# A change to a kernel

A Trainium2 kernel in raw Bass. Each change is traced through the code before it is run; then its result is given, and at the end why.

## The inputs

From the reference program:

~~~python
kernel_name = 'mk_decoder_preln_d1_seqx_r8_0b6122'
~~~

The reference program's inputs, by name, type and shape:

~~~text
x: float32 [4, 256, 128]
ctx_1024: float32 [4, 1601, 128]
L0_attn_P_q: float32 [16, 128, 64]
L0_attn_P_k: float32 [16, 128, 64]
L0_attn_P_v: float32 [16, 128, 64]
L0_attn_P_o: float32 [16, 128, 64]
L0_xattn_Wq: float32 [128, 1024]
L0_xattn_bq: float32 [1024]
L0_xattn_Wk: float32 [128, 1024]
L0_xattn_bk: float32 [1024]
L0_xattn_Wv: float32 [128, 1024]
L0_xattn_bv: float32 [1024]
L0_xattn_Wo: float32 [1024, 128]
L0_xattn_bo: float32 [128]
L0_xattn_ln_gamma: float32 [128]
L0_xattn_ln_beta: float32 [128]
L0_ffn_w_gate: int32 [384, 128]
L0_ffn_w_up: int32 [384, 128]
L0_ffn_w_down: int32 [128, 384]
~~~

## The kernel

This version passes the check below. Parts that the changes do not touch are left out, as marked.

~~~python
from contextlib import ExitStack
import concourse.bass as bass
from concourse import mybir
ALU = mybir.AluOpType
ACT = mybir.ActivationFunctionType
AX = mybir.AxisListType
F32 = mybir.dt.float32
F32R = mybir.dt.float32r
BF16 = mybir.dt.bfloat16
I32 = mybir.dt.int32
EPS = 1e-5
MASKED = -1e30
def decoder_layer(nc, x, ctx_t, pq_t, pk_t, pv, po, wq_t, bq_t, wk_t, bk_t, wv, bv, wo, bo, gamma, beta,
                  w_gate_t, w_up_t, w_down_t, out):
    B, SQ, D = x.shape
    SK = ctx_t.shape[2]
    DK, H = pq_t.shape[0], pq_t.shape[1]
    HV = wv.shape[1]
    P = 128
    QT = SQ // P
    NP = H // 2
    NC = HV // P
    KT = -(-SK // P)
    KL = SK - (KT - 1) * P
    CH = 4
    CW = SK // CH
    CL = SK - (CH - 1) * CW
    SKP = SK + SK % 2
    HID = w_gate_t.shape[1]
    HT = HID // P
    TEMP = 1.0 / float(DK) ** 0.5
    SHARP = float(DK) ** 0.5
    NU = H * QT
    NJ = NP * QT
    TG = -(-KT // 4)
    N_REST = 10
    NV = KT * 2
    with ExitStack() as ctx:
        def sb(name, shape, dt=F32):
            return ctx.enter_context(nc.sbuf_tensor(name, shape, dt))
        def pb(name, shape):
            return ctx.enter_context(nc.psum_tensor(name, shape, F32))
        def sem(name):
            return ctx.enter_context(nc.semaphore(name))
# ... lines 45 to 51 left out
        qbias = sb("qbias", [P, H])
        ub = sb("ub", [P, H])
        t0 = sb("t0", [P, H])
        bqs = sb("bqs", [DK, H])
        bks = sb("bks", [DK, H])
        bqk = sb("bqk", [DK, H])
        ones64 = sb("ones64", [DK, P])
        bv_c = sb("bv_c", [P, NC])
        bo_in = sb("bo_in", [P, D])
        bo_all = sb("bo_all", [P, D])
        gamma_all = sb("gamma_all", [P, D])
        beta_all = sb("beta_all", [P, D])
        gate_w = sb("gate_w", [P, HID])
        up_w = sb("up_w", [P, HID])
# ... lines 66 to 69 left out
        nhalf = sb("nhalf", [P, QT])
        x_in = sb("x_in", [P, QT, D])
        x1 = sb("x1", [P, QT, D])
        x2 = sb("x2", [P, QT, D])
        xn = [sb(f"xn{k}", [P, QT, D]) for k in range(3)]
        xt = [sb(f"xt{k}", [P, SQ]) for k in range(3)]
        spare = sb("spare", [P, 1])
        stats = sb("stats", [P, QT, 6])
        mv = sb("mv", [P, QT, 2])
        var = sb("var", [P, QT])
        rstd = sb("rstd", [P, QT])
# ... lines 81 to 106 left out
        rwide = sb("rwide", [P, 2, DK])
        o_self = probs[:, :, 0:HV]
        probs_t = sb("probs_t", [P, 2, 2, KT, P])
        rt = sb("rt", [P, P])
        attn_t = sb("attn_t", [P, NP, SQ])
        y = sb("y", [P, QT, D])
        h_e = sb("h_e", [P, HT, SQ])
        h_act = sb("h_act", [P, HT, SQ])
        fin = sb("fin", [P, QT, D])
        stage = vals[:, :, :].rearrange("p k v -> p (k v)")
        st_pq, st_pk, st_wq, st_wk = (
            stage[0:DK, i * H * D:(i + 1) * H * D].rearrange("p (h d) -> p h d", h=H) for i in range(4))
# ... lines 119 to 124 left out
        ps_t = [pb("ps_t0", [P, 512]), pb("ps_t1", [P, 512])]
        ps_o = pb("ps_o", [P, 512])
        ps_m = pb("ps_m", [P, 512])
        w_self = sem("w_self")
        w_cross = sem("w_cross")
        w_in = sem("w_in")
        x_got = sem("x_got")
        ctx_got = sem("ctx_got")
        out_put = sem("out_put")
        consts = sem("consts")
        fold_mm = sem("fold_mm")
        fold_cp = sem("fold_cp")
        prep = sem("prep")
        dve_step = sem("dve_step")
        wvhi_done = sem("wvhi_done")
# ... lines 140 to 143 left out
        var_done = sem("var_done")
        rstd_done = sem("rstd_done")
        xn_done = [sem(f"xn_done{k}") for k in range(3)]
# ... lines 147 to 179 left out
        sig_done = sem("sig_done")
        hact_done = sem("hact_done")
        down_mm = sem("down_mm")
        fin_done = sem("fin_done")
        block = ctx.enter_context(nc.Block())
        PRE_STEPS, BATCH_STEPS, TAIL_STEPS = 1, 151, 19
        NX = 3
        AV_CUT = (KT + 1) // 2
        def batches(eng, body, tail):
            body(0, False)
            with eng.Fori(1, B) as b:
                body(b, True)
            tail(B - 1)
        @block.sync
        def _(sp):
            def load(s, dst, src):
                sp.dma_start(dst, src).then_inc(s, 16)
            def load_x(b):
                sp.dma_start(x_in[:, :, :], x[b].rearrange("(t p) d -> p t d", p=P)).then_inc(x_got, 16)
            def load_ctx(b):
                sp.dma_start(ctx_raw[:, 0:SK], ctx_t[b]).then_inc(ctx_got, 16)
            load_x(0)
            load(w_self, st_pq, pq_t)
            load(w_self, st_pk, pk_t)
            load(w_cross, st_wq, wq_t)
            load(w_cross, st_wk, wk_t)
            load(w_cross, bqs[:, :], bq_t)
            load(w_cross, bks[:, :], bk_t)
            load(w_cross, w_wv, wv)
            load_ctx(0)
            rest = [
                (w_pv[:, :], pv), (w_po[:, :, :], po.rearrange("(c p) d -> p c d", p=P)),
                (w_wo[:, :, :], wo.rearrange("(c p) d -> p c d", p=P)),
                (bv_c[:, :], bv), (bo_in[:, :], bo.partition_broadcast(P)),
                (gamma_all[:, :], gamma.partition_broadcast(P)), (beta_all[:, :], beta.partition_broadcast(P)),
                (gate_int, w_gate_t), (up_int, w_up_t), (down_int, w_down_t.rearrange("(c p) d -> p c d", p=P)),
            ]
            assert len(rest) == N_REST
            for dst, src in rest:
                load(w_in, dst, src)
            with sp.Fori(1, B) as b:
                sp.wait_ge(x1_done, b)
                load_x(b)
                sp.wait_ge(ctxlo_done, b)
                load_ctx(b)
        @block.gpsimd
        def _(pool):
            pool.memset(ident[:, :], 0.0).then_inc(consts, 1)
            pool.memset(mask_b[:, :], 0.0).then_inc(consts, 1)
            pool.memset(nhalf[:, :], -0.5)
            pool.memset(ones64[:, :], 1.0)
            pool.memset(ctx_raw[:, SK:SKP], 0.0)
            pool.wait_ge(consts, 2)
            pool.affine_select(out=ident[:, :], in_=ident[:, :], compare_op=ALU.not_equal, fill=1.0, base=0,
                               pattern=[[-1, P]], channel_multiplier=1).then_inc(consts, 1)
            pool.affine_select(out=mask_b[:, :], in_=mask_b[:, :], compare_op=ALU.is_ge, fill=MASKED, base=P,
                               pattern=[[-1, SQ]], channel_multiplier=1).then_inc(consts, 1)
            pool.wait_ge(consts, 4)
            pool.tensor_copy(ident_b[:, :], ident[:, :]).then_inc(consts, 1)
            with pool.Fori(0, 4 * B) as k:
                pool.wait_ge(var_done, k + 1)
                pool.tensor_tensor(rstd[:, :], var[:, :], nhalf[:, :], ALU.pow).then_inc(rstd_done, 1)
        @block.tensor
        def _(pe):
            pe.wait_ge(consts, 5)
            for g in range(8):
                pe.wait_ge(w_self if g < 4 else w_cross, 32 if g < 4 else 80)
                wa, wb = (st_pq, st_pk) if g < 4 else (st_wq, st_wk)
                for j in range(4):
                    h = 4 * (g % 4) + j
                    if g >= 4 and j == 0:
                        pe.wait_ge(fold_cp, g - 3)
                    mm = pe.matmul(ps_s[:, g % 4, j * D:(j + 1) * D], wa[:, h, :], wb[:, h, :], start=True, stop=True)
                mm.then_inc(fold_mm, 1)
            for h in range(H):
                pe.matmul(ps_t[0][:, h:h + 1], st_wk[:, h, :], bqs[:, h:h + 1], start=True, stop=True)
                mm = pe.matmul(ps_t[1][:, h:h + 1], st_wq[:, h, :], bks[:, h:h + 1], start=True, stop=True)
            mm.then_inc(fold_mm, 1)
            pe.wait_ge(prep, 1)
            pe.matmul(ps_o[:, 0:H], ones64[:, :], bqk[:, :], start=True, stop=True).then_inc(fold_mm, 1)
            pe.wait_ge(prep, 3)
            pe.wait_ge(w_in, 16 * N_REST)
            for c in range(NC):
                mm = pe.matmul(ps_m[:, 0:D], bv_wide[:, c, :], w_wo[:, c, :], start=(c == 0), stop=(c == NC - 1))
            mm.then_inc(fold_mm, 1)
            pe.wait_ge(fold_cp, 12)
            pe.wait_ge(wvhi_done, 1)
            def transpose_rows(k, b):
                pe.wait_ge(xn_done[k], b + 1)
                for t in range(QT):
                    mm = pe.transpose(ps_m[:, t * P:(t + 1) * P], xn[k][:, t, :], ident[:, :])
                mm.then_inc(xt_mm[k], 1)
            def project_out(b):
                pe.wait_ge(attn_done, b * NJ + NJ)
                for t in range(QT):
                    for c in range(NP):
                        mm = pe.matmul(ps_o[:, t * P:(t + 1) * P], attn_t[:, c, t * P:(t + 1) * P], w_wo[:, c, :],
                                       start=(c == 0), stop=(c == NP - 1))
                mm.then_inc(y_mm, 1)
            def gate_up(b, c):
                if c == 0:
                    pe.wait_ge(xt_cp[2], b + 1)
                else:
                    pe.wait_ge(hact_done, b * HT + c)
                pe.matmul(ps_o[:, 0:SQ], gate_w[:, c * P:(c + 1) * P], xt[2][:, :], start=True, stop=True)
                pe.matmul(ps_o[:, SQ:2 * SQ], up_w[:, c * P:(c + 1) * P], xt[2][:, :], start=True,
                          stop=True).then_inc(ffn_mm, 1)
            def down(b):
                pe.wait_ge(hact_done, b * HT + HT)
                for t in range(QT):
                    for c in range(HT):
                        mm = pe.matmul(ps_o[:, t * P:(t + 1) * P], h_act[:, c, t * P:(t + 1) * P], down_w[:, c, :],
                                       start=(c == 0), stop=(c == HT - 1))
                mm.then_inc(down_mm, 1)
            def tail(b):
                project_out(b)
# ... lines 296 to 299 left out
            def body(b, follows):
                v_next = [0]
                def values(n):
                    for k in range(v_next[0], v_next[0] + n):
                        i, half = k // 2, k % 2
                        rows = P if i < KT - 1 else KL
                        keys, cols = slice(i * P, i * P + rows), slice(half * 512, half * 512 + 512)
                        if k == 0:
                            pe.wait_ge(ctxhi_done, b + 1)
                            pe.wait_ge(ctxlo_done, b + 1)
                        if k >= 2:
                            pe.wait_ge(v_cp, b * NV + (k - 1))
                        dst = ps_s[0:rows, 2 + k % 2, :]
                        pe.matmul(dst, ctx_hi[:, keys], wv_hi[:, cols], start=True, stop=False)
                        pe.matmul(dst, ctx_hi[:, keys], wv_lo[:, cols], start=False, stop=False)
                        pe.matmul(dst, ctx_lo[:, keys], wv_hi[:, cols], start=False, stop=True).then_inc(v_mm, 1)
                    v_next[0] += n
# ... lines 317 to 329 left out
                for h in range(H):
# ... lines 331 to 341 left out
                    pe.matmul(bank[:, P:P + SQ], q[:, P:SQ], xt[0][:, :], start=True, stop=False)
                    pe.matmul(bank[:, P:P + SQ], ident_b[:, :], mask_b[:, :], start=False,
                              stop=True).then_inc(logit_mm, 1)
                    if follows and h == 5:
                        transpose_rows(2, b - 1)
                    if follows and h in (7, 9, 11):
                        gate_up(b - 1, (h - 7) // 2)
                    if follows and h == 14:
                        down(b - 1)
                def self_values(t):
                    if t == 0:
                        pe.wait_ge(qs_cp, b * NP + NP)
                    else:
                        pe.wait_ge(os_done, b * QT + t)
                    for n in range(2):
                        mm = pe.matmul(ps_t[n][:, :], xt[0][:, t * P:(t + 1) * P], w_pv[:, n * 512:(n + 1) * 512],
                                       start=True, stop=True)
                    mm.then_inc(vs_mm, 1)
                def turn_self(t):
                    pe.wait_ge(os_done, b * QT + (t + 1))
                    if t == 0:
                        pe.wait_ge(es_done, b * H + H)
                    for c in range(NC):
                        mm = pe.transpose(ps_s[:, c // 4, (c % 4) * P:(c % 4 + 1) * P],
                                          o_self[:, t, c * P:(c + 1) * P], ident[:, :])
                    mm.then_inc(ot_mm, 1)
                def project_self(t):
                    pe.wait_ge(ot_cp, b * QT + (t + 1))
                    if t == 0 and follows:
                        pe.wait_ge(fin_done, b)
                    for c in range(NC):
                        mm = pe.matmul(ps_o[:, t * P:(t + 1) * P], o_self_t[:, c, :], w_po[:, c, :],
                                       start=(c == 0), stop=(c == NC - 1))
                    mm.then_inc(ys_mm, 1)
                self_values(0)
                values(2)
                turn_self(0)
                self_values(1)
                values(2)
                project_self(0)
                turn_self(1)
                values(2)
                project_self(1)
                values(4)
                transpose_rows(1, b)
                pe.wait_ge(xt_cp[1], b + 1)
                for t in range(QT):
                    mm = pe.matmul(ps_o[:, t * H:(t + 1) * H], xt[1][:, t * P:(t + 1) * P], ub[:, :],
                                   start=True, stop=True)
                mm.then_inc(t_mm, 1)
                def cross_q(p):
                    for a in range(2):
                        mm = pe.matmul(ps_m[:, a * SQ:(a + 1) * SQ], qk_cross[:, 2 * p + a, :], xt[1][:, :],
                                       start=True, stop=True)
                    mm.then_inc(q_mm, 1)
                def scores(u):
                    p, t, a = u // 4, u // 2 % 2, u % 2
                    at = a * SQ + t * P
                    hi, lo = q_hi[:, p % 2, at:at + P], q_lo[:, p % 2, at:at + P]
                    pe.wait_ge(qhi_done, b * NP + (p + 1))
                    pe.wait_ge(qlo_done, b * NP + (p + 1))
                    if u == 0:
                        pe.wait_ge(v_cp, b * NV + NV)
                    for c in range(CH):
                        if u > 0 and c != 1:
                            pe.wait_ge(exp_done, b * NU * NX + (NX * (u - 1) + max(c, 1)))
                        n = CW if c < CH - 1 else SKP - (CH - 1) * CW
                        keys, dst = slice(c * CW, c * CW + n), ps_s[:, c, 0:n]
                        pe.matmul(dst, hi, ctx_hi[:, keys], start=True, stop=False)
                        pe.matmul(dst, hi, ctx_lo[:, keys], start=False, stop=False)
                        pe.matmul(dst, lo, ctx_hi[:, keys], start=False, stop=True).then_inc(s_mm, 1)
                def transposes(u):
                    for g in range(TG):
                        if g < NX:
                            pe.wait_ge(exp_done, b * NU * NX + (NX * u + g + 1))
                        if u > 0 or g >= 2:
                            pe.wait_ge(pt_act if g % 2 == 0 else pt_dve, b * NU * 2 + (2 * u + g // 2))
                        for i in range(4 * g, min(4 * g + 4, KT)):
                            n = P if i < KT - 1 else KL
                            mm = pe.transpose(ps_t[g % 2][0:n, (i % 4) * P:(i % 4 + 1) * P],
                                              probs[:, u % 2, i * P:i * P + n], ident[:, :])
                        mm.then_inc(pt_mm, 1)
                def weigh(j, part):
                    p = j // QT
# ... lines 426 to 439 left out
                    if part == 1:
                        mm.then_inc(av_mm, 1)
                def turn_weights(j):
                    pe.wait_ge(rwide_done, b * NJ + (j + 1))
                    if j > 0:
                        pe.wait_ge(rt_cp, b * NJ + j)
                    pe.wait_ge(qlo_done, b * NP + min((2 * j + 2) // 4 + 1, NP))
                    pe.transpose(ps_m[:, 0:P], rwide[:, :, :].rearrange("p a k -> p (a k)"),
                                 ident[:, :]).then_inc(rt_mm, 1)
                cross_q(0)
                scores(0)
                for u in range(NU):
                    if u + 1 < NU:
                        scores(u + 1)
                    transposes(u)
                    if u >= 2:
                        weigh(u // 2 - 1, u % 2)
                        if u % 2 == 0:
                            turn_weights(u // 2 - 1)
                    if u % 4 == 1 and u // 4 + 1 < NP:
                        if u > 4:
# ... lines 461 to 465 left out
            batches(pe, body, tail)
        @block.scalar
        def _(act):
            act.wait_ge(w_cross, 80)
            act.activation(wv_hi[:, :], w_wv, ACT.Copy).then_inc(wvhi_done, 1)
            def copy_rows(k, b):
                act.wait_ge(xt_mm[k], b + 1)
                act.activation(xt[k][:, :], ps_m[:, 0:SQ], ACT.Copy).then_inc(xt_cp[k], 1)
            def gate_exp(b, c):
                act.wait_ge(ffn_mm, b * HT + (c + 1))
                act.activation(h_e[:, c, :], ps_o[:, 0:SQ], ACT.Exp, scale=-1.0).then_inc(sig_done, 1)
            def store(b):
                act.wait_ge(fin_done, b + 1)
                act.dma_start(out[b].rearrange("(t p) d -> p t d", p=P), fin[:, :, :]).then_inc(out_put, 16)
# ... lines 480 to 485 left out
            def body(b, follows):
                v_next = [0]
                def values(n):
                    for k in range(v_next[0], v_next[0] + n):
                        rows = P if k // 2 < KT - 1 else KL
                        act.wait_ge(v_mm, b * NV + (k + 1))
                        act.activation(vals[0:rows, k // 2, (k % 2) * 512:(k % 2 + 1) * 512],
                                       ps_s[0:rows, 2 + k % 2, :], ACT.Copy).then_inc(v_cp, 1)
                    v_next[0] += n
# ... lines 495 to 507 left out
                for h in range(H):
# ... lines 509 to 517 left out
                        ins = act.activation(es[:, h % 2, lo:lo + n], ps_s[:, h % 2, lo:lo + n], ACT.Exp,
                                             bias=nmx8[:, h, t:t + 1], scale=SHARP, accum_out=sums_s[:, t, h:h + 1])
                    ins.then_inc(es_done, 1)
                    if follows and h == 5:
                        copy_rows(2, b - 1)
                    if follows and h in (7, 9, 11):
                        gate_exp(b - 1, (h - 7) // 2)
                def copy_self(t):
                    act.wait_ge(ot_mm, b * QT + (t + 1))
                    if t > 0:
                        act.wait_ge(ys_mm, b * QT + t)
                    act.activation(o_self_t[:, :, :], ps_s[:, 0:2, :].rearrange("p b (c n) -> p (b c) n", n=P),
                                   ACT.Copy).then_inc(ot_cp, 1)
# ... lines 531 to 534 left out
                values(2)
                if follows:
                    store(b - 1)
                values(4)
                copy_rows(1, b)
                def cross_q_hi(p):
                    act.wait_ge(q_mm, b * NP + (p + 1))
                    for a in range(2):
                        ins = act.activation(q_hi[:, p % 2, a * SQ:(a + 1) * SQ], ps_m[:, a * SQ:(a + 1) * SQ],
                                             ACT.Identity, bias=qbias[:, 2 * p + a:2 * p + a + 1])
                    ins.then_inc(qhi_done, 1)
                def exps(u):
                    act.wait_ge(ebias_done, b * NU + (u + 1))
                    if u >= 2:
                        act.wait_ge(pt_mm, b * NU * TG + TG * (u - 1))
                    for k in range(NX):
                        c, n = (0, 2) if k == 0 else (k + 1, 1)
                        w = CW if c < CH - 1 else CL
                        act.activation(probs[:, u % 2, c * CW:c * CW + n * w].rearrange("p (c k) -> p c k", c=n),
                                       ps_s[:, c:c + n, 0:w], ACT.Exp, bias=ebias[:, u % 2:u % 2 + 1], scale=TEMP,
                                       accum_out=sums[:, u % 8, k:k + 1]).then_inc(exp_done, 1)
                def copy_group(u, g):
                    j, a = u // 2, u % 2
                    act.wait_ge(pt_mm, b * NU * TG + (TG * u + g + 1))
                    if g == 0 and j >= 2:
                        act.wait_ge(av_mm, b * NJ + (j - 1))
                    n = min(4, KT - 4 * g)
                    act.activation(probs_t[:, j % 2, a, 4 * g:4 * g + n, :],
                                   ps_t[0][:, 0:n * P].rearrange("p (i q) -> p i q", q=P),
                                   ACT.Copy).then_inc(pt_act, 1)
                def copy_weights(j):
                    act.wait_ge(rt_mm, b * NJ + (j + 1))
                    if j > 0:
                        act.wait_ge(attn_done, b * NJ + j)
                    act.activation(rt[:, :], ps_m[:, 0:P], ACT.Copy).then_inc(rt_cp, 1)
                cross_q_hi(0)
                exps(0)
                for u in range(NU):
                    copy_group(u, 0)
                    if u + 1 < NU:
# ... lines 575 to 585 left out
        def _(dve):
            steps, base = [0], [0]
            def then(ins):
                steps[0] += 1
                ins.then_inc(dve_step, 1)
                dve.wait_ge(dve_step, base[0] + steps[0])
            dve.wait_ge(w_self, 32)
            for g in range(4):
                dve.wait_ge(fold_mm, g + 1)
                dve.tensor_copy(qk_self[:, 4 * g:4 * g + 4, :],
                                ps_s[:, g, :].rearrange("p (h d) -> p h d", h=4)).then_inc(fold_cp, 1)
            dve.wait_ge(w_cross, 80)
            dve.tensor_tensor(bqk[:, :], bqs[:, :], bks[:, :], ALU.mult).then_inc(prep, 1)
            dve.wait_ge(wvhi_done, 1)
            dve.tensor_tensor(wv_lo[:, :], w_wv, wv_hi[:, :].bitcast(F32), ALU.subtract).then_inc(prep, 1)
            for g in range(4):
                dve.wait_ge(fold_mm, g + 5)
                dve.tensor_copy(qk_cross[:, 4 * g:4 * g + 4, :],
                                ps_s[:, g, :].rearrange("p (h d) -> p h d", h=4)).then_inc(fold_cp, 1)
            dve.wait_ge(w_in, 16 * N_REST)
            dve.tensor_copy(bv_wide, bv_c[:, :].unsqueeze(2).broadcast_to([P, NC, P])).then_inc(prep, 1)
            dve.tensor_scalar(gate_w[:, :], gate_int, 1.0 / 127.0, None, ALU.mult)
            dve.tensor_scalar(up_w[:, :], up_int, 1.0 / 127.0, None, ALU.mult)
            then(dve.tensor_scalar(down_w[:, :, :], down_int, 1.0 / 127.0, None, ALU.mult))
            dve.wait_ge(fold_mm, 9)
            dve.tensor_copy(qbias[:, :], ps_t[0][:, 0:H]).then_inc(fold_cp, 1)
            dve.tensor_copy(ub[:, :], ps_t[1][:, 0:H]).then_inc(fold_cp, 1)
            dve.wait_ge(fold_mm, 10)
            dve.tensor_copy(t0[:, :], ps_o[:, 0:H]).then_inc(fold_cp, 1)
            dve.wait_ge(fold_mm, 11)
            dve.tensor_tensor(bo_all[:, :], ps_m[:, 0:D], bo_in[:, :], ALU.add).then_inc(fold_cp, 1)
            assert steps[0] == PRE_STEPS
            def normalise(k, src, dst):
                for t in range(QT):
                    ins = dve.bn_stats(stats[:, t, :], src[:, t, :])
                then(ins)
                dve.memset(spare[:, :], 0.0)
                for t in range(QT):
                    ins = dve.bn_aggr(mv[:, t, :], stats[:, t, :])
                then(ins)
                dve.tensor_scalar(var[:, :], mv[:, :, 1], EPS, None, ALU.add).then_inc(var_done, 1)
                dve.wait_ge(rstd_done, k + 1)
                for t in range(QT):
                    ins = dve.tensor_scalar(dst[:, t, :], src[:, t, :], mv[:, t, 0:1], rstd[:, t:t + 1],
                                            ALU.subtract, ALU.mult)
                return ins
            def tail_rows(b, k):
                dve.wait_ge(y_mm, b + 1)
                for t in range(QT):
                    ins = dve.tensor_tensor(y[:, t, :], ps_o[:, t * P:(t + 1) * P], bo_all[:, :], ALU.add)
                then(ins)
                then(dve.tensor_tensor(y[:, :, :], y[:, :, :], xn[1][:, :, :], ALU.add))
                then(normalise(k, y, y))
                for t in range(QT):
                    ins = dve.tensor_tensor(y[:, t, :], y[:, t, :], gamma_all[:, :], ALU.mult)
                then(ins)
                for t in range(QT):
                    ins = dve.tensor_tensor(y[:, t, :], y[:, t, :], beta_all[:, :], ALU.add)
                then(ins)
                then(dve.tensor_tensor(x2[:, :, :], x1[:, :, :], y[:, :, :], ALU.add))
                normalise(k + 1, x2, xn[2]).then_inc(xn_done[2], 1)
            def tail_hidden(b, c):
                dve.wait_ge(sig_done, b * HT + (c + 1))
                then(dve.tensor_scalar(h_e[:, c, :], h_e[:, c, :], 1.0, None, ALU.add))
                then(dve.reciprocal(h_e[:, c, :], h_e[:, c, :]))
                then(dve.tensor_tensor(h_e[:, c, :], ps_o[:, 0:SQ], h_e[:, c, :], ALU.mult))
                dve.tensor_tensor(h_act[:, c, :], ps_o[:, SQ:2 * SQ], h_e[:, c, :], ALU.mult).then_inc(hact_done, 1)
            def tail_out(b):
                dve.wait_ge(down_mm, b + 1)
                dve.tensor_tensor(fin[:, :, :], ps_o[:, 0:SQ].rearrange("p (t d) -> p t d", d=D), x2[:, :, :],
                                  ALU.add).then_inc(fin_done, 1)
            def tail(b):
                steps[0] = BATCH_STEPS
                base[0] = PRE_STEPS + b * (BATCH_STEPS + TAIL_STEPS)
                tail_rows(b, 4 * b + 2)
                for c in range(HT):
                    tail_hidden(b, c)
                dve.wait_ge(out_put, b * 16)
                tail_out(b)
            def body(b, follows):
                if follows:
                    steps[0] = 0
                    base[0] = b * (BATCH_STEPS + TAIL_STEPS) + (PRE_STEPS - TAIL_STEPS)
                else:
                    steps[0] = 0
                    base[0] = PRE_STEPS
                k1 = 4 * b - 2 if follows else 0
                dve.wait_ge(x_got, b * 16 + 16)
                normalise(k1, x_in, xn[0]).then_inc(xn_done[0], 1)
                dve.wait_ge(ctxhi_done, b + 1)
                dve.tensor_tensor(ctx_lo[:, :], ctx_raw[:, :], ctx_hi[:, :].bitcast(F32),
                                  ALU.subtract).then_inc(ctxlo_done, 1)
                if follows:
                    tail_rows(b - 1, 4 * b - 1)
                def diagonal(h):
                    dve.wait_ge(es_done, b * H + (h + 1))
                    for t in range(QT):
                        ins = dve.scalar_tensor_tensor(out=junk[:, h % 2, t, :],
                                                       in0=es[:, h % 2, 2 * t * P:(2 * t + 1) * P],
                                                       scalar=1.0, in1=ident[:, :], op0=ALU.mult, op1=ALU.mult,
                                                       accum_out=diag_s[:, t, h:h + 1])
                    ins.then_inc(diag_done, 1)
                for h in range(H):
# ... lines 689 to 693 left out
                    then(ins)
                    dve.tensor_scalar(nmx8[:, h, :], nmx[:, h, :], SHARP, None, ALU.mult).then_inc(nmax_done, 1)
                    if h > 0:
                        diagonal(h - 1)
                    if follows and h in (8, 10, 12):
                        tail_hidden(b - 1, (h - 8) // 2)
                    if follows and h == 15:
                        tail_out(b - 1)
                diagonal(H - 1)
                then(dve.reciprocal(rsum_s[:, :, :], sums_s[:, :, :]))
                dve.wait_ge(diag_done, b * H + H)
# ... lines 705 to 709 left out
                        ins = dve.tensor_tensor(o_self[:, t, n * 512:(n + 1) * 512].rearrange("p (h k) -> p h k", k=DK),
                                                ps_t[n][:, :].rearrange("p (h k) -> p h k", k=DK), w, ALU.mult)
                    ins.then_inc(os_done, 1)
                dve.wait_ge(ys_mm, b * QT + QT)
                ins = dve.tensor_tensor(x1[:, :, :], ps_o[:, 0:SQ].rearrange("p (t d) -> p t d", d=D), x_in[:, :, :],
                                        ALU.add)
                ins.then_inc(x1_done, 1)
                dve.wait_ge(x1_done, b + 1)
                normalise(4 * b + 1, x1, xn[1]).then_inc(xn_done[1], 1)
                dve.wait_ge(t_mm, b + 1)
                for t in range(QT):
                    ins = dve.tensor_tensor(tterm[:, t, :], ps_o[:, t * H:(t + 1) * H], t0[:, :], ALU.add)
                then(ins)
                dve.tensor_scalar(tterm8[:, :, :], tterm[:, :, :], TEMP, None, ALU.mult).then_inc(t_done, 1)
                dve.wait_ge(t_done, b + 1)
                def cross_q_lo(p):
# ... lines 726 to 749 left out
                def copy_group(u, g):
                    j, a = u // 2, u % 2
                    dve.wait_ge(pt_mm, b * NU * TG + (TG * u + g + 1))
                    if g == 1 and j >= 2:
                        dve.wait_ge(av_mm, b * NJ + (j - 1))
                    n = min(4, KT - 4 * g)
                    rows = P if g < TG - 1 else KL
                    dve.tensor_copy(probs_t[0:rows, j % 2, a, 4 * g:4 * g + n, :],
                                    ps_t[1][0:rows, 0:n * P].rearrange("p (i q) -> p i q", q=P)).then_inc(pt_dve, 1)
# ... lines 759 to 766 left out
                def normal_out(j):
                    p, t = j // QT, j % QT
                    dve.wait_ge(rt_cp, b * NJ + (j + 1))
                    dve.wait_ge(av_mm, b * NJ + (j + 1))
                    dve.tensor_tensor(attn_t[:, p, t * P:(t + 1) * P], ps_o[:, 0:P], rt[:, :],
                                      ALU.mult).then_inc(attn_done, 1)
                cross_q_lo(0)
                maxima(0)
# ... lines 775 to 784 left out
                        cross_q_lo(u // 4 + 1)
                normal_out(NJ - 2)
                normal_out(NJ - 1)
                assert steps[0] == BATCH_STEPS + (TAIL_STEPS if follows else 0)
            batches(dve, body, tail)
def kernel(**inputs):
    import numpy as np
# ... lines 792 to 796 left out
    def by_head(w):
        return w.reshape(w.shape[0], -1, 64).transpose(2, 1, 0)
    laid = {
# ... lines 800 to 803 left out
        "pv": a["L0_attn_P_v"].transpose(1, 0, 2).reshape(128, -1),
        "po": a["L0_attn_P_o"].transpose(0, 2, 1).reshape(-1, 128),
        "wq_t": by_head(a["L0_xattn_Wq"]),
        "bq_t": a["L0_xattn_bq"].reshape(-1, 64).T,
        "wk_t": by_head(a["L0_xattn_Wk"]),
        "bk_t": a["L0_xattn_bk"].reshape(-1, 64).T,
        "wv": a["L0_xattn_Wv"],
        "bv": a["L0_xattn_bv"].reshape(-1, 128).T,
        "wo": a["L0_xattn_Wo"],
# ... lines 813 to 821 left out
    for name, v in laid.items():
        v = np.ascontiguousarray(v)
        arrays[f"in_{name}"] = v
        args.append(nc.dram_tensor(f"in_{name}", v.shape, mybir.dt.from_np(v.dtype), kind="ExternalInput").ap())
    out = nc.dram_tensor("out_x", a["x"].shape, F32, kind="ExternalOutput").ap()
# ... lines 827 to 830 left out
~~~

## The check

Each version is built for the chip and then run in the instruction-level simulator with its race detector on. The run must end, and the outputs must be finite and agree with the reference within bounds. A version can fail by a data race, a semaphore race, a deadlock, NaN or inf, wrong values, a read of memory that it has not written, or a refusal by the build. The simulator fills memory that was never written with NaN and refuses most reads of bytes that still belong to an earlier tile.

## Change 1, to the kernel above

~~~diff
--- before.py
+++ after.py
@@ -10,7 +10,7 @@
 I32 = mybir.dt.int32
 EPS = 1e-5
 MASKED = -1e30
-def decoder_layer(nc, x, ctx_t, pq_t, pk_t, pv, po, wq_t, bq_t, wk_t, bk_t, wv, bv, wo, bo, gamma, beta,
+def decoder_layer(nc, x, ctx_t, pq_t, pk_t, pv, po, wq_t, wk_t, wq, wk, bq, bk, wv, bv, wo, bo, gamma, beta,
                   w_gate_t, w_up_t, w_down_t, out):
     B, SQ, D = x.shape
     SK = ctx_t.shape[2]
@@ -52,10 +52,6 @@
         qbias = sb("qbias", [P, H])
         ub = sb("ub", [P, H])
         t0 = sb("t0", [P, H])
-        bqs = sb("bqs", [DK, H])
-        bks = sb("bks", [DK, H])
-        bqk = sb("bqk", [DK, H])
-        ones64 = sb("ones64", [DK, P])
         bv_c = sb("bv_c", [P, NC])
         bo_in = sb("bo_in", [P, D])
         bo_all = sb("bo_all", [P, D])
@@ -107,6 +103,8 @@
         rwide = sb("rwide", [P, 2, DK])
         o_self = probs[:, :, 0:HV]
         probs_t = sb("probs_t", [P, 2, 2, KT, P])
+        wide_wq, wide_wk, wide_bq, wide_bk = (
+            probs_t[:, :, :, :, :].rearrange("p j a i q -> p (j a i q)")[:, i * HV:(i + 1) * HV] for i in range(4))
         rt = sb("rt", [P, P])
         attn_t = sb("attn_t", [P, NP, SQ])
         y = sb("y", [P, QT, D])
@@ -125,14 +123,18 @@
         ps_t = [pb("ps_t0", [P, 512]), pb("ps_t1", [P, 512])]
         ps_o = pb("ps_o", [P, 512])
         ps_m = pb("ps_m", [P, 512])
+        ps_h = [ps_o, ps_m]
         w_self = sem("w_self")
         w_cross = sem("w_cross")
+        w_bias = sem("w_bias")
+        bias_mul = sem("bias_mul")
         w_in = sem("w_in")
         x_got = sem("x_got")
         ctx_got = sem("ctx_got")
         out_put = sem("out_put")
         consts = sem("consts")
         fold_mm = sem("fold_mm")
+        bias_done = sem("bias_done")
         fold_cp = sem("fold_cp")
         prep = sem("prep")
         dve_step = sem("dve_step")
@@ -182,7 +184,8 @@
         down_mm = sem("down_mm")
         fin_done = sem("fin_done")
         block = ctx.enter_context(nc.Block())
-        PRE_STEPS, BATCH_STEPS, TAIL_STEPS = 1, 151, 19
+        PRE_STEPS, BATCH_STEPS, TAIL_STEPS = 3, 151, 22
+        FIRST_STEPS = 2
         NX = 3
         AV_CUT = (KT + 1) // 2
         def batches(eng, body, tail):
@@ -203,8 +206,6 @@
             load(w_self, st_pk, pk_t)
             load(w_cross, st_wq, wq_t)
             load(w_cross, st_wk, wk_t)
-            load(w_cross, bqs[:, :], bq_t)
-            load(w_cross, bks[:, :], bk_t)
             load(w_cross, w_wv, wv)
             load_ctx(0)
             rest = [
@@ -217,6 +218,9 @@
             assert len(rest) == N_REST
             for dst, src in rest:
                 load(w_in, dst, src)
+            for dst, src in ((wide_wq, wq), (wide_wk, wk), (wide_bq, bq.partition_broadcast(P)),
+                             (wide_bk, bk.partition_broadcast(P))):
+                load(w_bias, dst, src)
             with sp.Fori(1, B) as b:
                 sp.wait_ge(x1_done, b)
                 load_x(b)
@@ -227,7 +231,6 @@
             pool.memset(ident[:, :], 0.0).then_inc(consts, 1)
             pool.memset(mask_b[:, :], 0.0).then_inc(consts, 1)
             pool.memset(nhalf[:, :], -0.5)
-            pool.memset(ones64[:, :], 1.0)
             pool.memset(ctx_raw[:, SK:SKP], 0.0)
             pool.wait_ge(consts, 2)
             pool.affine_select(out=ident[:, :], in_=ident[:, :], compare_op=ALU.not_equal, fill=1.0, base=0,
@@ -236,14 +239,21 @@
                                pattern=[[-1, SQ]], channel_multiplier=1).then_inc(consts, 1)
             pool.wait_ge(consts, 4)
             pool.tensor_copy(ident_b[:, :], ident[:, :]).then_inc(consts, 1)
-            with pool.Fori(0, 4 * B) as k:
+            pool.wait_ge(var_done, 1)
+            pool.tensor_tensor(rstd[:, :], var[:, :], nhalf[:, :], ALU.pow).then_inc(rstd_done, 1)
+            pool.wait_ge(w_bias, 64)
+            pool.tensor_tensor(wide_wk, wide_wk, wide_bq, ALU.mult).then_inc(bias_mul, 1)
+            pool.tensor_tensor(wide_wq, wide_wq, wide_bk, ALU.mult).then_inc(bias_mul, 1)
+            pool.wait_ge(bias_mul, 2)
+            pool.tensor_tensor(wide_bq, wide_bq, wide_bk, ALU.mult).then_inc(bias_mul, 1)
+            with pool.Fori(1, 4 * B) as k:
                 pool.wait_ge(var_done, k + 1)
                 pool.tensor_tensor(rstd[:, :], var[:, :], nhalf[:, :], ALU.pow).then_inc(rstd_done, 1)
         @block.tensor
         def _(pe):
             pe.wait_ge(consts, 5)
             for g in range(8):
-                pe.wait_ge(w_self if g < 4 else w_cross, 32 if g < 4 else 80)
+                pe.wait_ge(w_self if g < 4 else w_cross, 32 if g < 4 else 48)
                 wa, wb = (st_pq, st_pk) if g < 4 else (st_wq, st_wk)
                 for j in range(4):
                     h = 4 * (g % 4) + j
@@ -251,18 +261,12 @@
                         pe.wait_ge(fold_cp, g - 3)
                     mm = pe.matmul(ps_s[:, g % 4, j * D:(j + 1) * D], wa[:, h, :], wb[:, h, :], start=True, stop=True)
                 mm.then_inc(fold_mm, 1)
-            for h in range(H):
-                pe.matmul(ps_t[0][:, h:h + 1], st_wk[:, h, :], bqs[:, h:h + 1], start=True, stop=True)
-                mm = pe.matmul(ps_t[1][:, h:h + 1], st_wq[:, h, :], bks[:, h:h + 1], start=True, stop=True)
-            mm.then_inc(fold_mm, 1)
-            pe.wait_ge(prep, 1)
-            pe.matmul(ps_o[:, 0:H], ones64[:, :], bqk[:, :], start=True, stop=True).then_inc(fold_mm, 1)
-            pe.wait_ge(prep, 3)
+            pe.wait_ge(prep, 2)
             pe.wait_ge(w_in, 16 * N_REST)
             for c in range(NC):
                 mm = pe.matmul(ps_m[:, 0:D], bv_wide[:, c, :], w_wo[:, c, :], start=(c == 0), stop=(c == NC - 1))
             mm.then_inc(fold_mm, 1)
-            pe.wait_ge(fold_cp, 12)
+            pe.wait_ge(fold_cp, 9)
             pe.wait_ge(wvhi_done, 1)
             def transpose_rows(k, b):
                 pe.wait_ge(xn_done[k], b + 1)
@@ -277,12 +281,13 @@
                                        start=(c == 0), stop=(c == NP - 1))
                 mm.then_inc(y_mm, 1)
             def gate_up(b, c):
+                bank = ps_h[c % 2]
                 if c == 0:
                     pe.wait_ge(xt_cp[2], b + 1)
-                else:
-                    pe.wait_ge(hact_done, b * HT + c)
-                pe.matmul(ps_o[:, 0:SQ], gate_w[:, c * P:(c + 1) * P], xt[2][:, :], start=True, stop=True)
-                pe.matmul(ps_o[:, SQ:2 * SQ], up_w[:, c * P:(c + 1) * P], xt[2][:, :], start=True,
+                if c >= 2:
+                    pe.wait_ge(hact_done, b * HT + (c - 1))
+                pe.matmul(bank[:, 0:SQ], gate_w[:, c * P:(c + 1) * P], xt[2][:, :], start=True, stop=True)
+                pe.matmul(bank[:, SQ:2 * SQ], up_w[:, c * P:(c + 1) * P], xt[2][:, :], start=True,
                           stop=True).then_inc(ffn_mm, 1)
             def down(b):
                 pe.wait_ge(hact_done, b * HT + HT)
@@ -342,12 +347,13 @@
                     pe.matmul(bank[:, P:P + SQ], q[:, P:SQ], xt[0][:, :], start=True, stop=False)
                     pe.matmul(bank[:, P:P + SQ], ident_b[:, :], mask_b[:, :], start=False,
                               stop=True).then_inc(logit_mm, 1)
+                    if follows and h == 4:
+                        transpose_rows(2, b - 1)
                     if follows and h == 5:
-                        transpose_rows(2, b - 1)
-                    if follows and h in (7, 9, 11):
-                        gate_up(b - 1, (h - 7) // 2)
-                    if follows and h == 14:
-                        down(b - 1)
+                        gate_up(b - 1, 0)
+                        gate_up(b - 1, 1)
+                    if follows and h == 9:
+                        gate_up(b - 1, 2)
                 def self_values(t):
                     if t == 0:
                         pe.wait_ge(qs_cp, b * NP + NP)
@@ -375,6 +381,8 @@
                     mm.then_inc(ys_mm, 1)
                 self_values(0)
                 values(2)
+                if follows:
+                    down(b - 1)
                 turn_self(0)
                 self_values(1)
                 values(2)
@@ -382,9 +390,11 @@
                 turn_self(1)
                 values(2)
                 project_self(1)
-                values(4)
+                values(2)
                 transpose_rows(1, b)
+                values(1)
                 pe.wait_ge(xt_cp[1], b + 1)
+                pe.wait_ge(bias_done, 1)
                 for t in range(QT):
                     mm = pe.matmul(ps_o[:, t * H:(t + 1) * H], xt[1][:, t * P:(t + 1) * P], ub[:, :],
                                    start=True, stop=True)
@@ -410,8 +420,8 @@
                         pe.matmul(dst, hi, ctx_hi[:, keys], start=True, stop=False)
                         pe.matmul(dst, hi, ctx_lo[:, keys], start=False, stop=False)
                         pe.matmul(dst, lo, ctx_hi[:, keys], start=False, stop=True).then_inc(s_mm, 1)
-                def transposes(u):
-                    for g in range(TG):
+                def transposes(u, groups):
+                    for g in groups:
                         if g < NX:
                             pe.wait_ge(exp_done, b * NU * NX + (NX * u + g + 1))
                         if u > 0 or g >= 2:
@@ -447,13 +457,16 @@
                     pe.transpose(ps_m[:, 0:P], rwide[:, :, :].rearrange("p a k -> p (a k)"),
                                  ident[:, :]).then_inc(rt_mm, 1)
                 cross_q(0)
+                values(1)
                 scores(0)
                 for u in range(NU):
                     if u + 1 < NU:
                         scores(u + 1)
-                    transposes(u)
+                    transposes(u, (0, 1))
                     if u >= 2:
                         weigh(u // 2 - 1, u % 2)
+                    transposes(u, range(2, TG))
+                    if u >= 2:
                         if u % 2 == 0:
                             turn_weights(u // 2 - 1)
                     if u % 4 == 1 and u // 4 + 1 < NP:
@@ -466,14 +479,14 @@
             batches(pe, body, tail)
         @block.scalar
         def _(act):
-            act.wait_ge(w_cross, 80)
+            act.wait_ge(w_cross, 48)
             act.activation(wv_hi[:, :], w_wv, ACT.Copy).then_inc(wvhi_done, 1)
             def copy_rows(k, b):
                 act.wait_ge(xt_mm[k], b + 1)
                 act.activation(xt[k][:, :], ps_m[:, 0:SQ], ACT.Copy).then_inc(xt_cp[k], 1)
             def gate_exp(b, c):
                 act.wait_ge(ffn_mm, b * HT + (c + 1))
-                act.activation(h_e[:, c, :], ps_o[:, 0:SQ], ACT.Exp, scale=-1.0).then_inc(sig_done, 1)
+                act.activation(h_e[:, c, :], ps_h[c % 2][:, 0:SQ], ACT.Exp, scale=-1.0).then_inc(sig_done, 1)
             def store(b):
                 act.wait_ge(fin_done, b + 1)
                 act.dma_start(out[b].rearrange("(t p) d -> p t d", p=P), fin[:, :, :]).then_inc(out_put, 16)
@@ -518,10 +531,13 @@
                         ins = act.activation(es[:, h % 2, lo:lo + n], ps_s[:, h % 2, lo:lo + n], ACT.Exp,
                                              bias=nmx8[:, h, t:t + 1], scale=SHARP, accum_out=sums_s[:, t, h:h + 1])
                     ins.then_inc(es_done, 1)
+                    if follows and h == 4:
+                        copy_rows(2, b - 1)
                     if follows and h == 5:
-                        copy_rows(2, b - 1)
-                    if follows and h in (7, 9, 11):
-                        gate_exp(b - 1, (h - 7) // 2)
+                        gate_exp(b - 1, 0)
+                        gate_exp(b - 1, 1)
+                    if follows and h == 9:
+                        gate_exp(b - 1, 2)
                 def copy_self(t):
                     act.wait_ge(ot_mm, b * QT + (t + 1))
                     if t > 0:
@@ -535,8 +551,9 @@
                 values(2)
                 if follows:
                     store(b - 1)
-                values(4)
+                values(2)
                 copy_rows(1, b)
+                values(1)
                 def cross_q_hi(p):
                     act.wait_ge(q_mm, b * NP + (p + 1))
                     for a in range(2):
@@ -568,6 +585,7 @@
                         act.wait_ge(attn_done, b * NJ + j)
                     act.activation(rt[:, :], ps_m[:, 0:P], ACT.Copy).then_inc(rt_cp, 1)
                 cross_q_hi(0)
+                values(1)
                 exps(0)
                 for u in range(NU):
                     copy_group(u, 0)
@@ -589,13 +607,26 @@
                 steps[0] += 1
                 ins.then_inc(dve_step, 1)
                 dve.wait_ge(dve_step, base[0] + steps[0])
-            dve.wait_ge(w_self, 32)
+            def normalise(k, src, dst):
+                for t in range(QT):
+                    ins = dve.bn_stats(stats[:, t, :], src[:, t, :])
+                then(ins)
+                dve.memset(spare[:, :], 0.0)
+                for t in range(QT):
+                    ins = dve.bn_aggr(mv[:, t, :], stats[:, t, :])
+                then(ins)
+                dve.tensor_scalar(var[:, :], mv[:, :, 1], EPS, None, ALU.add).then_inc(var_done, 1)
+                dve.wait_ge(rstd_done, k + 1)
+                for t in range(QT):
+                    ins = dve.tensor_scalar(dst[:, t, :], src[:, t, :], mv[:, t, 0:1], rstd[:, t:t + 1],
+                                            ALU.subtract, ALU.mult)
+                return ins
+            dve.wait_ge(x_got, 16)
+            normalise(0, x_in, xn[0]).then_inc(xn_done[0], 1)
             for g in range(4):
                 dve.wait_ge(fold_mm, g + 1)
                 dve.tensor_copy(qk_self[:, 4 * g:4 * g + 4, :],
                                 ps_s[:, g, :].rearrange("p (h d) -> p h d", h=4)).then_inc(fold_cp, 1)
-            dve.wait_ge(w_cross, 80)
-            dve.tensor_tensor(bqk[:, :], bqs[:, :], bks[:, :], ALU.mult).then_inc(prep, 1)
             dve.wait_ge(wvhi_done, 1)
             dve.tensor_tensor(wv_lo[:, :], w_wv, wv_hi[:, :].bitcast(F32), ALU.subtract).then_inc(prep, 1)
             for g in range(4):
@@ -608,27 +639,8 @@
             dve.tensor_scalar(up_w[:, :], up_int, 1.0 / 127.0, None, ALU.mult)
             then(dve.tensor_scalar(down_w[:, :, :], down_int, 1.0 / 127.0, None, ALU.mult))
             dve.wait_ge(fold_mm, 9)
-            dve.tensor_copy(qbias[:, :], ps_t[0][:, 0:H]).then_inc(fold_cp, 1)
-            dve.tensor_copy(ub[:, :], ps_t[1][:, 0:H]).then_inc(fold_cp, 1)
-            dve.wait_ge(fold_mm, 10)
-            dve.tensor_copy(t0[:, :], ps_o[:, 0:H]).then_inc(fold_cp, 1)
-            dve.wait_ge(fold_mm, 11)
             dve.tensor_tensor(bo_all[:, :], ps_m[:, 0:D], bo_in[:, :], ALU.add).then_inc(fold_cp, 1)
             assert steps[0] == PRE_STEPS
-            def normalise(k, src, dst):
-                for t in range(QT):
-                    ins = dve.bn_stats(stats[:, t, :], src[:, t, :])
-                then(ins)
-                dve.memset(spare[:, :], 0.0)
-                for t in range(QT):
-                    ins = dve.bn_aggr(mv[:, t, :], stats[:, t, :])
-                then(ins)
-                dve.tensor_scalar(var[:, :], mv[:, :, 1], EPS, None, ALU.add).then_inc(var_done, 1)
-                dve.wait_ge(rstd_done, k + 1)
-                for t in range(QT):
-                    ins = dve.tensor_scalar(dst[:, t, :], src[:, t, :], mv[:, t, 0:1], rstd[:, t:t + 1],
-                                            ALU.subtract, ALU.mult)
-                return ins
             def tail_rows(b, k):
                 dve.wait_ge(y_mm, b + 1)
                 for t in range(QT):
@@ -644,19 +656,25 @@
                 then(ins)
                 then(dve.tensor_tensor(x2[:, :, :], x1[:, :, :], y[:, :, :], ALU.add))
                 normalise(k + 1, x2, xn[2]).then_inc(xn_done[2], 1)
-            def tail_hidden(b, c):
-                dve.wait_ge(sig_done, b * HT + (c + 1))
-                then(dve.tensor_scalar(h_e[:, c, :], h_e[:, c, :], 1.0, None, ALU.add))
-                then(dve.reciprocal(h_e[:, c, :], h_e[:, c, :]))
-                then(dve.tensor_tensor(h_e[:, c, :], ps_o[:, 0:SQ], h_e[:, c, :], ALU.mult))
-                dve.tensor_tensor(h_act[:, c, :], ps_o[:, SQ:2 * SQ], h_e[:, c, :], ALU.mult).then_inc(hact_done, 1)
+            def tail_hidden(b, c, parts=(0, 1, 2)):
+                if 0 in parts:
+                    dve.wait_ge(sig_done, b * HT + (c + 1))
+                    then(dve.tensor_scalar(h_e[:, c, :], h_e[:, c, :], 1.0, None, ALU.add))
+                    then(dve.reciprocal(h_e[:, c, 0:P], h_e[:, c, 0:P]))
+                if 1 in parts:
+                    then(dve.reciprocal(h_e[:, c, P:SQ], h_e[:, c, P:SQ]))
+                if 2 in parts:
+                    bank = ps_h[c % 2]
+                    then(dve.tensor_tensor(h_e[:, c, :], bank[:, 0:SQ], h_e[:, c, :], ALU.mult))
+                    dve.tensor_tensor(h_act[:, c, :], bank[:, SQ:2 * SQ], h_e[:, c, :],
+                                      ALU.mult).then_inc(hact_done, 1)
             def tail_out(b):
                 dve.wait_ge(down_mm, b + 1)
                 dve.tensor_tensor(fin[:, :, :], ps_o[:, 0:SQ].rearrange("p (t d) -> p t d", d=D), x2[:, :, :],
                                   ALU.add).then_inc(fin_done, 1)
             def tail(b):
                 steps[0] = BATCH_STEPS
-                base[0] = PRE_STEPS + b * (BATCH_STEPS + TAIL_STEPS)
+                base[0] = b * (BATCH_STEPS + TAIL_STEPS) + (PRE_STEPS - FIRST_STEPS)
                 tail_rows(b, 4 * b + 2)
                 for c in range(HT):
                     tail_hidden(b, c)
@@ -665,13 +683,13 @@
             def body(b, follows):
                 if follows:
                     steps[0] = 0
-                    base[0] = b * (BATCH_STEPS + TAIL_STEPS) + (PRE_STEPS - TAIL_STEPS)
+                    base[0] = b * (BATCH_STEPS + TAIL_STEPS) + (PRE_STEPS - FIRST_STEPS - TAIL_STEPS)
                 else:
-                    steps[0] = 0
-                    base[0] = PRE_STEPS
-                k1 = 4 * b - 2 if follows else 0
-                dve.wait_ge(x_got, b * 16 + 16)
-                normalise(k1, x_in, xn[0]).then_inc(xn_done[0], 1)
+                    steps[0] = FIRST_STEPS
+                    base[0] = PRE_STEPS - FIRST_STEPS
+                if follows:
+                    dve.wait_ge(x_got, b * 16 + 16)
+                    normalise(4 * b - 2, x_in, xn[0]).then_inc(xn_done[0], 1)
                 dve.wait_ge(ctxhi_done, b + 1)
                 dve.tensor_tensor(ctx_lo[:, :], ctx_raw[:, :], ctx_hi[:, :].bitcast(F32),
                                   ALU.subtract).then_inc(ctxlo_done, 1)
@@ -695,10 +713,8 @@
                     dve.tensor_scalar(nmx8[:, h, :], nmx[:, h, :], SHARP, None, ALU.mult).then_inc(nmax_done, 1)
                     if h > 0:
                         diagonal(h - 1)
-                    if follows and h in (8, 10, 12):
-                        tail_hidden(b - 1, (h - 8) // 2)
-                    if follows and h == 15:
-                        tail_out(b - 1)
+                    if follows and 6 <= h < 6 + 3 * HT:
+                        tail_hidden(b - 1, (h - 6) // 3, ((h - 6) % 3,))
                 diagonal(H - 1)
                 then(dve.reciprocal(rsum_s[:, :, :], sums_s[:, :, :]))
                 dve.wait_ge(diag_done, b * H + H)
@@ -710,6 +726,13 @@
                         ins = dve.tensor_tensor(o_self[:, t, n * 512:(n + 1) * 512].rearrange("p (h k) -> p h k", k=DK),
                                                 ps_t[n][:, :].rearrange("p (h k) -> p h k", k=DK), w, ALU.mult)
                     ins.then_inc(os_done, 1)
+                    if follows and t == 0:
+                        tail_out(b - 1)
+                    if not follows and t == 0:
+                        for k, (dst, src) in enumerate(((qbias, wide_wk), (ub, wide_wq), (t0, wide_bq))):
+                            dve.wait_ge(bias_mul, k + 1)
+                            ins = dve.tensor_reduce(dst[:, :], src.rearrange("p (h k) -> p h k", k=DK), AX.X, ALU.add)
+                        ins.then_inc(bias_done, 1)
                 dve.wait_ge(ys_mm, b * QT + QT)
                 ins = dve.tensor_tensor(x1[:, :, :], ps_o[:, 0:SQ].rearrange("p (t d) -> p t d", d=D), x_in[:, :, :],
                                         ALU.add)
@@ -804,9 +827,11 @@
         "pv": a["L0_attn_P_v"].transpose(1, 0, 2).reshape(128, -1),
         "po": a["L0_attn_P_o"].transpose(0, 2, 1).reshape(-1, 128),
         "wq_t": by_head(a["L0_xattn_Wq"]),
-        "bq_t": a["L0_xattn_bq"].reshape(-1, 64).T,
         "wk_t": by_head(a["L0_xattn_Wk"]),
-        "bk_t": a["L0_xattn_bk"].reshape(-1, 64).T,
+        "wq": a["L0_xattn_Wq"],
+        "wk": a["L0_xattn_Wk"],
+        "bq": a["L0_xattn_bq"],
+        "bk": a["L0_xattn_bk"],
         "wv": a["L0_xattn_Wv"],
         "bv": a["L0_xattn_bv"].reshape(-1, 128).T,
         "wo": a["L0_xattn_Wo"],
~~~

### Trace

1. Hunks in order.
- Signature: `bq_t`, `bk_t` go; `wq`, `wk`, `bq`, `bk` come.
- SBUF: `bqs`, `bks`, `bqk`, `ones64` go; `wide_*` become views of `probs_t`.
- `ps_h = [ps_o, ps_m]`; new semaphores `w_bias`, `bias_mul`, `bias_done`.
- Step constants become 3, 151, 22, with `FIRST_STEPS = 2`.
- SP: `w_cross` has three loads; four loads go to `w_bias`.
- Pool: first `pow` peeled, three multiplies added, loop from 1.
- PE: bias folds removed, `gate_up` alternates banks, tail pieces and `values` move, `transposes` splits around `weigh`.
- ACT: matching moves.
- DVE: first `normalise` moves to the preamble, `tail_hidden` splits, `tail_out` moves, reductions added.
- Host: `laid` entries.

2. Sizes. The `pt_act` count uses `2 * u + g // 2`, so TG = 4. The last DVE copy uses `rows = P if g < TG - 1 else KL` with `n = min(4, KT - 4 * g)`, which fits KT = 13. D = 128, H = 16, DK = 64, HV = 1024, QT = 2, NP = 8. HT = 3, from `h in (7, 9, 11)`. `probs_t` holds 2·2·13·128 = 6656 floats per partition; four views need 4096. They fit.

3. Arguments. `laid` now runs pv, po, wq_t, wk_t, wq, wk, bq, bk, wv, which is the signature order. `wq` is [128, 1024], as `by_head` needs, and matches `wide_wq`.

4. Is the bias mathematics the same? Formerly `qbias` was Wk times bq summed over 64 keys, `ub` Wq times bk, `t0` bq times bk. Pool forms `wide_wk*wide_bq`, `wide_wq*wide_bk`, `wide_bq*wide_bk`; DVE reduces `"p (h k) -> p h k"` along k into `qbias`, `ub`, `t0`. Same sums.

5. Ordering of those bytes. Pool waits `w_bias` 64, four loads of 16. `wide_bq` is overwritten only after `bias_mul` 2, so both earlier multiplies have completed. DVE waits 1, 2, 3 before each reduction. `bias_done` rides on the last, and PE waits for it before reading `ub`. ACT reads `qbias` after `q_mm`, which follows that PE wait; `t0` is read after `t_mm`. The next printed writers of `probs_t` are the two `copy_group`s, behind `pt_mm` and so behind `bias_done`. Views of lines 119 to 124 are not shown; whether any lies in `probs_t` cannot be read.

6. Preamble counts. `fold_mm`: eight groups plus the `bv_wide` product make 9, and DVE waits 9. `fold_cp`: 4 + 4 + 1 = 9, PE waits 9. `prep`: `wv_lo`, then `bv_wide`, so 2. `w_cross`: 48. The removed DVE `w_cross` wait is covered by `wvhi_done`, since ACT waits 48 before reading `w_wv`. The removed `w_self` wait is covered by `fold_mm`.

7. Could the early `normalise` hang? It needs `x_got` 16, loaded first by SP, and Pool's peeled `pow`, which follows only the constants. PE groups 4 to 7 need `fold_cp`, which DVE supplies afterwards. Pool then waits on `w_bias`, loads that themselves wait on nothing. Pool's loop resumes at k = 1 with `var_done` 2, which DVE raises after the reductions. No cycle.

8. `dve_step`. Preamble: 2 in `normalise`, 1 on `down_w`, total 3. First body: base 1, steps 2, next wait is 4; it ends at 1 + 151 = 152. Body b = 1: base 173 − 21 = 152, ending 325. Body 2: base 346 − 21 = 325. `tail_rows` has 10, `tail_hidden` four each, 10 + 12 = 22. Tail after b = 1: 173 + 1 + 151 = 325. All agree.

9. Banks of `gate_up`. At h = 4, xn[2] is transposed into `ps_m` and ACT copies it. At h = 5, chunk 0 waits `xt_cp[2]` and writes `ps_o`; chunk 1 writes `ps_m`, whose reader is finished by the same wait. Chunk 2 at h = 9 waits `hact_done` b·3 + 1, reached after DVE's two reads of `ps_o` and ACT's exponential. The next printed `ps_m` write is `transpose_rows(1, b)`, behind `down`'s wait for all three. `self_q` is not shown; the `qs_cp` wait before `self_values` writes `ps_t` suggests it uses `ps_t`.

10. Does h = 9 lock? PE issues logits 9, then waits for chunk 0's part 2 at DVE h = 8. That needs logits 8 and `es_done` for h = 7, both earlier. ACT exponentiates chunks 0 and 1 at h = 5, chunk 2 at h = 9. DVE uses h = 6..8, 9..11, 12..14. The parts keep add, reciprocal of each half, then multiply, each under `then`, so same-engine reads are fenced.

11. `down` and `tail_out`. `down` waits `hact_done` full, from h = 14, so `ps_o` is free. DVE waits `down_mm` after `os_done` for t = 0; PE issued `down` before `turn_self(0)`. `project_self(0)` waits `fin_done`, so `ps_o` is not overwritten early. ACT's `store` still waits `fin_done`. No printed body wait frees `fin` from the older store; moving the write later does not weaken any earlier guard.

12. `values`. The end goes 2, 2, 2, 2, 1, 1 on PE; ACT's printed tail 2, then 2, 1, 1 matches. k = 24 waits for 23 copies, k = 25 for 24; ACT copies k = 24 before `cross_q_hi(0)` and k = 25 before `exps(0)`. `scores(0)` waits for all NV = 26. `cross_q(0)` needs only `xt_cp[1]`, waited above it.

13. Split `transposes`. `weigh` now precedes groups 2 and 3 of unit u. Could it wait on something behind those groups? Its probability blocks belong to units u − 1 or older at even u, all transposed already. Reuse of `ps_o` needs `normal_out` of the previous j. After the DVE loop come `normal_out(NJ - 2)` and `normal_out(NJ - 1)`, so in the loop it likely lands in the same even u. If it sat behind `copy_group(u, 3)`, PE and DVE would lock; lines 426 to 439 and 775 to 784 are left out, so this stays open and is not a finding.

14. Tail with the new banks: chunks 0 and 1 issue, chunk 2 waits chunk 0; DVE needs only `sig_done`. `ps_m` is free, since `project_out` waits all `attn_done`, which follows `rt_cp`. It runs through.

15. Weighing. No printed line shows a race, miscount or wrong value. The riskiest new access is `probs_t` as staging, closed by `pe.wait_ge(bias_done, 1)` ahead of the cross phase; the remaining doubt is the unseen DVE order around `weigh`, a deadlock if adverse. The forecast is a pass.

Verdict before the run: it passes the check (chance of passing: 72 in 100).

### Result

The version passed the check.

## Why change 1 passed

A near version deadlocked:

~~~text
DeadlockException: Deadlock detected!
simulate(): machine quiescent with 22 timeline(s) still parked — deadlock:
  Core 0: DVE waits for an instruction of its own.
  The program has branches, so an instruction said to be still to come may never run.
  Core 0: DVE is stuck at I-7243 (Memset, kernel.py:614): dve_step (Sem113) is 153 and must be >
~~~

From that version to this one:

~~~diff
--- before.py
+++ after.py
@@ -675,5 +675,5 @@
             def tail(b):
                 steps[0] = BATCH_STEPS
-                base[0] = PRE_STEPS + b * (BATCH_STEPS + TAIL_STEPS)
+                base[0] = b * (BATCH_STEPS + TAIL_STEPS) + (PRE_STEPS - FIRST_STEPS)
                 tail_rows(b, 4 * b + 2)
                 for c in range(HT):
@@ -684,5 +684,5 @@
                 if follows:
                     steps[0] = 0
-                    base[0] = b * (BATCH_STEPS + TAIL_STEPS) + (PRE_STEPS - TAIL_STEPS)
+                    base[0] = b * (BATCH_STEPS + TAIL_STEPS) + (PRE_STEPS - FIRST_STEPS - TAIL_STEPS)
                 else:
                     steps[0] = FIRST_STEPS
@@ -809,5 +809,5 @@
                 normal_out(NJ - 2)
                 normal_out(NJ - 1)
-                print("STEPS", follows, steps[0])
+                assert steps[0] == BATCH_STEPS + (TAIL_STEPS if follows else 0)
             batches(dve, body, tail)
 def kernel(**inputs):
~~~

The easiest place to break was the counting of `dve_step`. `then` waits until `dve_step` reaches the total `base[0] + steps[0]`, and this change moves two counted steps of the first `normalise` out of the first body into the preamble. The rule comes from the code: each body's base plus its starting `steps[0]` must equal the increments already made.

The preamble makes 3. The first body starts at base 1 with `steps[0] = FIRST_STEPS`, so it ends at 1 + 151 = 152. For b = 1, the line with `PRE_STEPS - FIRST_STEPS - TAIL_STEPS` gives 173 + 3 − 2 − 22 = 152, so the next wait is for 153, which the first `then` supplies.

The near version left out `- FIRST_STEPS`: 173 + 3 − 22 = 154. Its first wait in that body is for 155, while the increment before it brings the count only to 153. The message shows `dve_step` at 153, stuck at a Memset, with DVE waiting on itself. That fits `dve.memset(spare[:, :], 0.0)` after the first `then` of `normalise`; the required value is cut off in the message, so 155 is computed.

`tail` had the same excess of 2: 176 instead of 174 for b = 1. That run never got there.

The trace in hindsight. Step 8 decided it: its 152, 325 and 22 recount correctly, and it tested the base for a middle body and for the tail. Step 13 rested on left-out lines around `weigh` and `normal_out`; the pass settles its open doubt for the simulator, since a PE and DVE lock there would have stopped the run. Step 9 guessed that `self_q` uses `ps_t`, step 5 left the views of the omitted lines open, and step 14 leaned on a `tail` that is partly omitted; no race or wrong value came of any of them in the run. Step 11 found no `fin` guard in the printed body, and parts of that body are left out; the simulator flagged nothing there, and what a chip would do is not run.

To carry over. When counted steps move from a loop's first trip into its preamble, recompute every base of the running semaphore count (first trip, later trips and tail) against the increments actually made before it.
